# Three-layer graph attention with feed-forward blocks and layer norms

A Trainium2 kernel in raw Bass, and a series of changes to it. Each change is traced through the code, then its result is given.

Each unit is one pair of graphs in one layer, and every engine walks the units two at a time as `Unit(j, c)`, unrolling a lone pair and using `Fori` over a run of pairs whose keys agree. The vector engine forms node dots, masks, row maxima, residuals and statistics; the tensor engine does transposes and matmuls; the scalar engine does exponentials, GELU and the high halves of split operands; gpsimd computes reciprocal standard deviations and affine steps. The units are software-pipelined: while unit u runs its feed-forward chunks, unit u+1 is aggregated and normalised and unit u+2 is scored. Layer outputs go to `x_store`, masks go to `mask_store`, and the last layer adds the original input and normalises once more. All order between engines comes from counting semaphores, and in the loops most wait values are computed from the unit number.

## The inputs

The reference program's inputs, by name, type and shape:

~~~text
x: float32 [32, 256, 256]
adj: int32 [32, 256, 256]
L0_gnn_attn_w: float32 [3, 512]
L0_gnn_attn_b: float32 [3]
L0_gnn_W1: float32 [3, 256, 1024]
L0_gnn_b1: float32 [3, 1024]
L0_gnn_W2: float32 [3, 1024, 256]
L0_gnn_b2: float32 [3, 256]
L0_gnn_g1: float32 [3, 256]
L0_gnn_beta1: float32 [3, 256]
L0_gnn_g2: float32 [3, 256]
L0_gnn_beta2: float32 [3, 256]
~~~

## The kernel

This version passes the check below.

~~~python
from contextlib import ExitStack, nullcontext
import concourse.bass as bass
from concourse import mybir
F32 = mybir.dt.float32
BF16 = mybir.dt.bfloat16
F16 = mybir.dt.float16
I32 = mybir.dt.int32
U8 = mybir.dt.uint8
ALU = mybir.AluOpType
ACT = mybir.ActivationFunctionType
P = 128
EPS = 1e-5
SLOPE = 0.2
MASKED = -3.0e38
LEAST = -3.4e38
class Unit:
    def __init__(self, pair, c):
        self.pair, self.c = pair, c
        self.par = c % 2
        self.half = pair + c // 2
        self.n = 2 * pair + c
    def plus(self, k):
        return Unit(self.pair, self.c + k)
def not_first(w):
    return not (isinstance(w.n, int) and w.n == 0)
def runs(keys, cuts):
    a = 0
    for b in range(1, len(keys) + 1):
        if b == len(keys) or keys[b] != keys[a] or b in cuts:
            yield a, b
            a = b
def over_pairs(eng, a, b):
    return eng.Fori(a, b) if b - a > 1 else nullcontext(a)
def gnn_kernel(nc, x, adj, attn_w, attn_b, W1, b1, W2, b2, g1, beta1, g2, beta2, out):
    B, N, D = x.shape
    L, _, F = W1.shape
    R = N // P
    G = 2
    T = G * R
    TOK = T * P
    KD = D // P
    FC = F // P
    PL = B // G
    U = L * PL
    PAIRS = U // 2
    TD = T * D
    NB1 = 3
    def layer(u):
        return u // PL if 0 <= u < U else None
    x_d = x.rearrange("(u g) (r q) d -> u q g r d", g=G, q=P)
    out_d = out.rearrange("(u g) (r q) d -> u q g r d", g=G, q=P)
    adj_d = adj.rearrange("(u g) (r q) j -> u q g r j", g=G, q=P)
    MASK_BYTES = P * T * N * 2
    mask_store = nc.dram_tensor("mask_store", [PL * MASK_BYTES], U8, kind="Internal").ap()
    with ExitStack() as ctx:
        def sb(name, shape, dt):
            return ctx.enter_context(nc.sbuf_tensor(name, shape, dt))
        def psum(name, shape, dt):
            return ctx.enter_context(nc.psum_tensor(name, shape, dt))
        def sem(name):
            return ctx.enter_context(nc.semaphore(name))
        x_store = sb("x_store", [P, PL * TD], F32)
        w_stage = [x_store[:, l * KD * F:(l + 1) * KD * F] for l in range(2 * L)]
        w1_stage = [w_stage[2 * l].rearrange("p (k f) -> p k f", k=KD) for l in range(L)]
        w2_stage = [w_stage[2 * l + 1].rearrange("p (c d) -> p c d", c=FC) for l in range(L)]
        w1_hi = sb("w1_hi", [P, L, KD, F], BF16)
        w1_lo = sb("w1_lo", [P, L, KD, F], BF16)
        w2_hi = sb("w2_hi", [P, L, FC, D], BF16)
        w2_lo = sb("w2_lo", [P, L, FC, D], BF16)
        g1_col = sb("g1_col", [P, L, KD], F32)
        beta1_col = sb("beta1_col", [P, L, KD], F32)
        b1_col = sb("b1_col", [P, L, FC], F32)
        g1_row = sb("g1_row", [P, L, D], F32)
        shift1_row = sb("shift1_row", [P, L, D], F32)
        g2_row = sb("g2_row", [P, L, D], F32)
        beta2_row = sb("beta2_row", [P, L, D], F32)
        attn_row = sb("attn_row", [P, L, 2 * D], F32)
        attn_b_row = sb("attn_b_row", [P, L], F32)
        ident = sb("ident", [P, P], F32)
        neg_eye = sb("neg_eye", [P, R, N], F32)
        eps_c = sb("eps_c", [P, T], F32)
        mhalf_c = sb("mhalf_c", [P, T], F32)
        x_in = [sb(f"x_in{i}", [P, T, D], F32) for i in range(2)]
        stage = [sb(f"stage{i}", [P, T, D], F32) for i in range(2)]
        adj_in = [s[:].bitcast(I32) for s in stage]
        x0_in, fin = stage
        mask = [sb(f"mask{i}", [P, T, N], BF16) for i in range(2)]
        junk = [sb(f"junk{i}", [P, D], F32) for i in range(2)]
        ty = sb("ty", [P, T, D], F32)
        e1 = sb("e1", [P, T, N], F32)
        e2 = sb("e2", [P, T, N], F32)
        pt_hi = sb("pt_hi", [P, G, R, N], F16)
        pt_lo = sb("pt_lo", [P, G, R, N], F16)
        x_hi = sb("x_hi", [P, T, D], BF16)
        x_lo = sb("x_lo", [P, T, D], BF16)
        nrm = [sb(f"nrm{i}", [P, T, D], F32) for i in range(2)]
        nt_hi = [sb(f"nt_hi{i}", [P, KD, TOK], F16) for i in range(2)]
        nt_lo = [sb(f"nt_lo{i}", [P, KD, TOK], F16) for i in range(2)]
        g_f = [sb(f"g_f{i}", [P, TOK], F32) for i in range(2)]
        g_hi = [sb(f"g_hi{i}", [P, TOK], BF16) for i in range(3)]
        g_lo = [sb(f"g_lo{i}", [P, TOK], BF16) for i in range(3)]
        zb = sb("zb", [P, T, D], F32)
        b2_row = zb[:, 0:L, :]
        dots = sb("dots", [P, 2, T], F32)
        smax = sb("smax", [P, T], F32)
        cb = sb("cb", [P, T], F32)
        zm = sb("zm", [P, T], F32)
        rmax = sb("rmax", [P, T], F32)
        bias1 = sb("bias1", [P, T], F32)
        bias2 = sb("bias2", [P, T], F32)
        den = sb("den", [P, T], F32)
        rden = sb("rden", [P, T], F32)
        bs = [sb(f"bs{i}", [P, T, 6], F32) for i in range(3)]
        mv = [sb(f"mv{i}", [P, T, 2], F32) for i in range(3)]
        rs = [sb(f"rs{i}", [P, T], F32) for i in range(3)]
        ve = [sb(f"ve{i}", [P, T], F32) for i in range(3)]
        marker = sb("marker", [P, 1], F32)
        nmr = sb("nmr", [P, T], F32)
        s_bank = psum("s_bank", [P, G, N], F32)
        xb = psum("xb", [P, 2 * 512], F32)
        f1_bank = [psum(f"f1_bank{i}", [P, TOK], F32) for i in range(NB1)]
        f2_bank = psum("f2_bank", [P, T, D], F32)
        xb_pt = xb[:].rearrange("p (g c i) -> p g c i", g=G, c=R)
        xb_agg = xb[:].rearrange("p (t d) -> p t d", t=T)
        xb_nt = xb[:].rearrange("p (k n) -> p k n", k=KD)
        s_x = [sem(f"s_x{i}") for i in range(2)]
        s_adj = [sem(f"s_adj{i}") for i in range(2)]
        s_mask = [sem(f"s_mask{i}") for i in range(2)]
        s_mstore = [sem(f"s_mstore{i}") for i in range(2)]
        s_xstore = [sem(f"s_xstore{i}") for i in range(2)]
        s_x0 = sem("s_x0in")
        s_out = sem("s_out")
        s_attn_p = sem("s_attn_p")
        s_col = sem("s_col")
        s_row = sem("s_row")
        s_w = [sem(f"s_w{i}") for i in range(2 * L)]
        s_const = sem("s_const")
        s_ident = sem("s_ident")
        s_whi = sem("s_whi")
        s_wlo = sem("s_wlo")
        s_b1ps = sem("s_b1ps")
        s_b1 = sem("s_b1")
        s_shift = sem("s_shift")
        s_dots = sem("s_dots")
        s_conv1 = sem("s_conv1")
        s_conv = sem("s_conv")
        s_sj = sem("s_sj")
        s_smax = sem("s_smax")
        s_bstep = sem("s_bstep")
        s_bias = sem("s_bias")
        s_exp = sem("s_exp")
        s_p = sem("s_p")
        s_rden = sem("s_rden")
        s_pt = sem("s_pt")
        s_pthi = sem("s_pthi")
        s_ptlo = sem("s_ptlo")
        s_xhi = sem("s_xhi")
        s_xlo = sem("s_xlo")
        s_agg = sem("s_agg")
        s_y = sem("s_y")
        s_bn = [sem(f"s_bn{i}") for i in range(3)]
        s_mv = [sem(f"s_mv{i}") for i in range(3)]
        s_ve = [sem(f"s_ve{i}") for i in range(3)]
        s_rs = [sem(f"s_rs{i}") for i in range(3)]
        s_n1 = sem("s_n1")
        s_nt = sem("s_nt")
        s_nthi = sem("s_nthi")
        s_ntlo = sem("s_ntlo")
        s_f1 = sem("s_f1")
        s_gelu = sem("s_gelu")
        s_ghi = sem("s_ghi")
        s_glo = sem("s_glo")
        s_f2 = sem("s_f2")
        s_hb1 = sem("s_hb1")
        s_hb = sem("s_hb")
        s_z = sem("s_z")
        s_n2 = sem("s_n2")
        s_xa1 = sem("s_xa1")
        s_xa = sem("s_xa")
        s_fin = sem("s_fin")
        s_nmr = sem("s_nmr")
        s_norm3 = sem("s_norm3")
        FIN0 = (L - 1) * PL
        CUTS = (1, FIN0 // 2 + 1, FIN0 // 2 + 2)
        def stored_mask(at):
            return mask_store[bass.ds(at, MASK_BYTES)].rearrange("(q b) -> q b", q=P)
        def mask_bytes(w):
            return mask[w.par][:].rearrange("q t d -> q (t d)").bitcast(U8)
        block = ctx.enter_context(nc.Block())
        @block.sync
        def _(sp):
            def load_x(w, l, p):
                if l == 0:
                    src = x_d[p]
                else:
                    sp.wait_ge(s_xstore[w.par], 16 * (w.half - PL // 2 + 1))
                    src = x_store[:, bass.ts(p, TD)].rearrange("q (t d) -> q t d", t=T)
                dst = x_in[w.par][:].rearrange("q (g r) d -> q g r d", g=G) if l == 0 else x_in[w.par][:]
                sp.dma_start(dst, src).then_inc(s_x[w.par], 16)
            def load_adj(w, p):
                dst = adj_in[w.par].rearrange("q (g r) d -> q g r d", g=G)
                sp.dma_start(dst, adj_d[p]).then_inc(s_adj[w.par], 16)
            def load_mask(w, l, at):
                if l == 1:
                    sp.wait_ge(s_mstore[w.par], 16 * (PL // 2))
                sp.wait_ge(s_smax, w.n - 1)
                sp.dma_start(mask_bytes(w), stored_mask(at)).then_inc(s_mask[w.par], 16)
            def row(dst, src, s):
                sp.dma_start(dst, src).then_inc(s, 16)
            u0 = Unit(0, 0)
            load_x(u0, 0, 0)
            row(attn_row[:], attn_w.partition_broadcast(P), s_attn_p)
            row(attn_b_row[:], attn_b.partition_broadcast(P), s_attn_p)
            load_adj(u0, 0)
            load_x(u0.plus(1), 0, 1)
            load_adj(u0.plus(1), 1)
            with nc.allow_non_contiguous_dma(reason="a few parameters, feature on the partition"):
                row(g1_col[:], g1.rearrange("l (k p) -> p l k", p=P), s_col)
                row(beta1_col[:], beta1.rearrange("l (k p) -> p l k", p=P), s_col)
                row(b1_col[:], b1.rearrange("l (c p) -> p l c", p=P), s_col)
            for l in range(L):
                sp.dma_start(w1_stage[l], W1[l].rearrange("(k p) f -> p k f", p=P)).then_inc(s_w[2 * l], 16)
                sp.dma_start(w2_stage[l], W2[l].rearrange("(c p) d -> p c d", p=P)).then_inc(s_w[2 * l + 1], 16)
                if l == 0:
                    row(g1_row[:], g1.partition_broadcast(P), s_row)
                    row(shift1_row[:], beta1.partition_broadcast(P), s_row)
                    row(b2_row, b2.partition_broadcast(P), s_row)
                    row(g2_row[:], g2.partition_broadcast(P), s_row)
                    row(beta2_row[:], beta2.partition_broadcast(P), s_row)
            for k in range(2):
                sp.wait_ge(s_conv, k + 1)
                load_adj(u0.plus(k + 2), k + 2)
            sp.wait_ge(s_y, T)
            load_x(u0.plus(2), 0, 2)
            sp.wait_ge(s_wlo, 2 * L)
            sp.wait_ge(s_whi, 2 * L)
            sp.wait_ge(s_b1ps, 1)
            def step_key(u):
                return (layer(u - 1), layer(u + 3), layer(u + 4), layer(u - 2))
            def step(u, key):
                l_prev, l_x, l_next, l_fin = key
                last = L - 1
                places = {}
                for k, l in ((-1, l_prev), (-2, l_fin), (3, l_x), (4, l_next)):
                    if l is not None:
                        v = u.n + k - PL * l
                        if k == 4 and l > 0:
                            v = v * MASK_BYTES
                        places[k, l] = v if isinstance(v, int) else sp.snap(v)
                def at(k, l):
                    return places[k, l]
                if l_prev == last:
                    v = u.plus(-1)
                    if not (isinstance(v.n, int) and v.n == FIN0):
                        sp.wait_ge(s_fin, v.n - FIN0)
                    sp.dma_start(x0_in[:].rearrange("q (g r) d -> q g r d", g=G), x_d[at(-1, last)])\
                      .then_inc(s_x0, 16)
                elif l_prev is not None:
                    v = u.plus(-1)
                    sp.wait_ge(s_xa, v.n + 1)
                    sp.dma_start(x_store[:, bass.ts(at(-1, l_prev), TD)].rearrange("q (t d) -> q t d", t=T),
                                 zb[:]).then_inc(s_xstore[v.par], 16)
                if l_fin == last:
                    v = u.plus(-2)
                    sp.wait_ge(s_norm3, v.n - FIN0 + 1)
                    sp.dma_start(out_d[at(-2, last)], fin[:].rearrange("q (g r) d -> q g r d", g=G))\
                      .then_inc(s_out, 16)
                if l_x is not None:
                    v = u.plus(3)
                    sp.wait_ge(s_y, T * (v.n - 1))
                    load_x(v, l_x, at(3, l_x))
                if l_next == 0:
                    v = u.plus(4)
                    sp.wait_ge(s_conv, v.n - 1)
                    load_adj(v, at(4, 0))
                elif l_next is not None:
                    load_mask(u.plus(4), l_next, at(4, l_next))
            keys = [(step_key(2 * j), step_key(2 * j + 1)) for j in range(PAIRS + 1)]
            for a, b in runs(keys, CUTS):
                with over_pairs(sp, a, b) as j:
                    for c in range(2):
                        step(Unit(j, c), keys[a][c])
            sp.wait_ge(s_out, 16 * PL)
        @block.tensor
        def _(pe):
            def scores(w):
                pe.wait_ge(s_dots, 2 * T * (w.n + 1))
                pe.wait_ge(s_smax, w.n)
                for t in range(T):
                    mm = pe.transpose(s_bank[:, t // R, (t % R) * P:(t % R + 1) * P],
                                      dots[:, 1, t:t + 1].to_broadcast([P, P]), ident[:])
                mm.then_inc(s_sj, 1)
            def p_transposes(w):
                pe.wait_ge(s_p, T * (w.n + 1))
                pe.wait_ge(s_ntlo, w.n)
                for t in range(T):
                    for c in range(R):
                        mm = pe.transpose(xb_pt[:, t // R, c, (t % R) * P:(t % R + 1) * P],
                                          e1[:, t, c * P:(c + 1) * P], ident[:])
                mm.then_inc(s_pt, 1)
            def aggregate(w):
                pe.wait_ge(s_ptlo, w.n + 1)
                pe.wait_ge(s_xlo, w.n + 1)
                for t in range(T):
                    g, r = t // R, t % R
                    parts = [(a, b, c) for c in range(R) for a, b in ((pt_hi, x_hi), (pt_hi, x_lo), (pt_lo, x_hi))]
                    for i, (a, b, c) in enumerate(parts):
                        mm = pe.matmul(xb_agg[:, t, :], a[:, g, c, r * P:(r + 1) * P], b[:, g * R + c, :],
                                       start=(i == 0), stop=(i == len(parts) - 1))
                    if r == R - 1:
                        mm.then_inc(s_agg, 1)
            def n_transposes(w):
                pe.wait_ge(s_n1, w.n + 1)
                for k in range(KD):
                    for t in range(T):
                        mm = pe.transpose(xb_nt[:, k, t * P:(t + 1) * P],
                                          nrm[w.par][:, t, k * P:(k + 1) * P], ident[:])
                mm.then_inc(s_nt, 1)
            def hidden(u, l, c):
                if c == 0:
                    pe.wait_ge(s_ntlo, u.n + 1)
                pe.wait_ge(s_gelu, FC * u.n + max(0, c - NB1 + 1))
                parts = [(a, b, k) for k in range(KD) for a, b in ((w1_hi, nt_hi), (w1_hi, nt_lo), (w1_lo, nt_hi))]
                for i, (a, b, k) in enumerate(parts):
                    mm = pe.matmul(f1_bank[c % NB1][:], a[:, l, k, c * P:(c + 1) * P], b[u.par][:, k, :],
                                   start=(i == 0), stop=(i == len(parts) - 1))
                mm.then_inc(s_f1, 1)
            def project(u, l, c):
                pe.wait_ge(s_glo, FC * u.n + c + 1)
                if c == 0:
                    pe.wait_ge(s_z, u.n)
                for t in range(T):
                    for i, (a, b) in enumerate(((g_hi, w2_hi), (g_hi, w2_lo), (g_lo, w2_hi))):
                        mm = pe.matmul(f2_bank[:, t, :], a[c % 3][:, t * P:(t + 1) * P], b[:, l, c, :],
                                       start=(c == 0 and i == 0 and t % 2 == 0), stop=(c == FC - 1 and i == 2),
                                       skip_group_check=True)
                mm.then_inc(s_f2, 1)
            pe.wait_ge(s_ident, 1)
            scores(Unit(0, 0))
            scores(Unit(0, 1))
            p_transposes(Unit(0, 0))
            aggregate(Unit(0, 0))
            pe.wait_ge(s_col, 48)
            for l in range(L):
                pe.wait_ge(s_w[2 * l], 16)
                for c in range(FC):
                    for k in range(KD):
                        mm = pe.matmul(f1_bank[0][:, l * FC + c:l * FC + c + 1], w1_stage[l][:, k, c * P:(c + 1) * P],
                                       beta1_col[:, l, k:k + 1], start=(k == 0), stop=(k == KD - 1))
            mm.then_inc(s_b1ps, 1)
            n_transposes(Unit(0, 0))
            pe.wait_ge(s_b1, 1)
            pe.wait_ge(s_wlo, 2 * L)
            pe.wait_ge(s_whi, 2 * L)
            def iteration(u, l, mid, front):
                hidden(u, l, 0)
                hidden(u, l, 1)
                hidden(u, l, 2)
                if mid:
                    p_transposes(u.plus(1))
                project(u, l, 0)
                hidden(u, l, 3)
                project(u, l, 1)
                if mid:
                    aggregate(u.plus(1))
                hidden(u, l, 4)
                project(u, l, 2)
                hidden(u, l, 5)
                if front:
                    scores(u.plus(2))
                project(u, l, 3)
                hidden(u, l, 6)
                if mid:
                    n_transposes(u.plus(1))
                project(u, l, 4)
                hidden(u, l, 7)
                for c in range(5, FC):
                    project(u, l, c)
            keys = [tuple((layer(2 * j + c), layer(2 * j + c + 1) is not None, layer(2 * j + c + 2) is not None)
                          for c in range(2)) for j in range(PAIRS)]
            for a, b in runs(keys, CUTS):
                with over_pairs(pe, a, b) as j:
                    for c in range(2):
                        iteration(Unit(j, c), *keys[a][c])
        @block.scalar
        def _(act):
            def exps(w):
                act.wait_ge(s_bias, w.n + 1)
                act.wait_ge(s_pt, w.n)
                for t in range(T):
                    act.activation(e1[:, t, :], ty[:, t, :], ACT.Exp, bias=bias1[:, t:t + 1]).then_inc(s_exp, 1)
                    act.activation(e2[:, t, :], ty[:, t, :], ACT.Exp, bias=bias2[:, t:t + 1],
                                   scale=SLOPE).then_inc(s_exp, 1)
            def p_high(w):
                act.wait_ge(s_pt, w.n + 1)
                act.wait_ge(s_agg, G * w.n)
                act.activation(pt_hi[:].rearrange("p g c i -> p (g c i)"), xb[:], ACT.Identity).then_inc(s_pthi, 1)
            def x_high(w):
                act.wait_ge(s_x[w.par], 16 * (w.half + 1))
                act.wait_ge(s_agg, G * w.n)
                act.activation(x_hi[:], x_in[w.par][:], ACT.Identity).then_inc(s_xhi, 1)
            def n_high(w):
                act.wait_ge(s_nt, w.n + 1)
                act.activation(nt_hi[w.par][:].rearrange("p k n -> p (k n)"), xb[:], ACT.Identity)\
                   .then_inc(s_nthi, 1)
            def gelu(u, l, c):
                act.wait_ge(s_f1, FC * u.n + c + 1)
                act.wait_ge(s_glo, FC * u.n + max(0, c - 1))
                act.activation(g_f[c % 2][:], f1_bank[c % NB1][:], ACT.Gelu, bias=b1_col[:, l, c:c + 1])\
                   .then_inc(s_gelu, 1)
            def g_high(u, c):
                act.wait_ge(s_gelu, FC * u.n + c + 1)
                act.wait_ge(s_f2, FC * u.n + max(0, c - 2))
                act.activation(g_hi[c % 3][:], g_f[c % 2][:], ACT.Identity).then_inc(s_ghi, 1)
            def store_mask(w):
                act.wait_ge(s_conv, w.n + 1)
                act.dma_start(stored_mask(w.n * MASK_BYTES), mask_bytes(w)).then_inc(s_mstore[w.par], 16)
            def final_norm(w):
                act.wait_ge(s_nmr, w.n - FIN0 + 1)
                for t in range(T):
                    a = act.activation(fin[:, t, :], fin[:, t, :], ACT.Identity, bias=nmr[:, t:t + 1],
                                       scale=rs[2][:, t:t + 1])
                a.then_inc(s_norm3, 1)
            store_mask(Unit(0, 0))
            exps(Unit(0, 0))
            act.wait_ge(s_col, 48)
            act.wait_ge(s_w[0], 16)
            def split_high(l):
                act.wait_ge(s_w[2 * l], 16)
                for k in range(KD):
                    a = act.activation(w1_hi[:, l, k, :], w1_stage[l][:, k, :], ACT.Identity,
                                       scale=g1_col[:, l, k:k + 1])
                a.then_inc(s_whi, 1)
                act.wait_ge(s_w[2 * l + 1], 16)
                act.activation(w2_hi[:, l, :, :], w2_stage[l], ACT.Identity).then_inc(s_whi, 1)
            split_high(0)
            p_high(Unit(0, 0))
            x_high(Unit(0, 0))
            split_high(1)
            store_mask(Unit(0, 1))
            exps(Unit(0, 1))
            split_high(2)
            n_high(Unit(0, 0))
            def iteration(u, l, mid, l_front, fin_):
                gelu(u, l, 0)
                g_high(u, 0)
                gelu(u, l, 1)
                g_high(u, 1)
                if mid:
                    p_high(u.plus(1))
                gelu(u, l, 2)
                g_high(u, 2)
                if mid:
                    x_high(u.plus(1))
                gelu(u, l, 3)
                g_high(u, 3)
                if fin_:
                    final_norm(u.plus(-2))
                for c in range(4, FC):
                    gelu(u, l, c)
                    g_high(u, c)
                    if c == FC - 2 and l_front == 0:
                        store_mask(u.plus(2))
                if mid:
                    n_high(u.plus(1))
                if l_front is not None:
                    exps(u.plus(2))
            act.wait_ge(s_b1, 1)
            keys = [tuple((layer(u), layer(u + 1) is not None, layer(u + 2), layer(u - 2) == L - 1)
                          for u in (2 * j, 2 * j + 1)) for j in range(PAIRS)]
            for a, b in runs(keys, CUTS):
                with over_pairs(act, a, b) as j:
                    for c in range(2):
                        iteration(Unit(j, c), *keys[a][c])
            for k in (-2, -1):
                final_norm(Unit(PAIRS, k))
        @block.vector
        def _(dve):
            def node_dots(w, l):
                dve.wait_ge(s_x[w.par], 16 * (w.half + 1))
                dve.wait_ge(s_sj, w.n)
                dve.wait_ge(s_bias, w.n)
                for s in (1, 0):
                    for t in range(T):
                        i = (1 - s) * T + t
                        dve.wait_ge(s_dots, 2 * T * w.n + max(0, i - 1))
                        dve.scalar_tensor_tensor(junk[t % 2][:], x_in[w.par][:, t, :], 1.0,
                                                     attn_row[:, l, s * D:(s + 1) * D], ALU.mult, ALU.mult,
                                                     accum_out=dots[:, s, t:t + 1]).then_inc(s_dots, 1)
            def make_mask(w):
                dve.wait_ge(s_adj[w.par], 16 * (w.half + 1))
                if not_first(w):
                    dve.wait_ge(s_smax, w.n - 1)
                dve.wait_ge(s_mstore[w.par], 16 * w.half)
                eye = neg_eye[:].rearrange("p r n -> p (r n)")
                for g in range(G):
                    v = dve.tensor_tensor(mask[w.par][:, g * R:(g + 1) * R, :].rearrange("p r n -> p (r n)"),
                                          adj_in[w.par][:, g * R:(g + 1) * R, :].rearrange("p r n -> p (r n)"),
                                          eye, ALU.is_le)
                v.then_inc(s_conv1, 1)
                dve.wait_ge(s_conv1, w.n + 1)
                m = mask[w.par][:].rearrange("p t n -> p (t n)")
                dve.tensor_scalar(m, m, MASKED, None, ALU.mult).then_inc(s_conv, 1)
            def row_max(w, l):
                dve.wait_ge(s_sj, w.n + 1)
                if l == 0:
                    dve.wait_ge(s_conv, w.n + 1)
                else:
                    dve.wait_ge(s_mask[w.par], 16 * (w.half - PL // 2 + 1))
                dve.wait_ge(s_dots, 2 * T * (w.n + 1))
                dve.wait_ge(s_exp, 2 * T * w.n)
                dve.wait_ge(s_n1, w.n)
                dve.tensor_scalar(cb[:], dots[:, 0, :], attn_b_row[:, l:l + 1], None, ALU.add).then_inc(s_bstep, 1)
                for t in range(T):
                    v = dve.tensor_tensor_reduce(ty[:, t, :], s_bank[:, t // R, :], mask[w.par][:, t, :], 1.0,
                                                 LEAST, ALU.add, ALU.max, smax[:, t:t + 1])
                v.then_inc(s_smax, 1)
                dve.wait_ge(s_smax, w.n + 1)
                dve.wait_ge(s_bstep, 3 * w.n + 1)
                dve.tensor_tensor(zm[:], smax[:], cb[:], ALU.add).then_inc(s_bstep, 1)
                dve.wait_ge(s_bstep, 3 * w.n + 2)
                dve.scalar_tensor_tensor(rmax[:], zm[:], SLOPE, zm[:], ALU.mult, ALU.max).then_inc(s_bstep, 1)
                dve.wait_ge(s_bstep, 3 * w.n + 3)
                dve.tensor_tensor(bias1[:], cb[:], rmax[:], ALU.subtract)
                dve.scalar_tensor_tensor(bias2[:], cb[:], SLOPE, rmax[:], ALU.mult, ALU.subtract).then_inc(s_bias, 1)
            def combine(w):
                for t in range(T):
                    dve.wait_ge(s_exp, 2 * T * w.n + 2 * t + 2)
                    dve.scalar_tensor_tensor(e1[:, t, :], e1[:, t, :], 1.0, e2[:, t, :], ALU.mult, ALU.max,
                                             accum_out=den[:, t:t + 1]).then_inc(s_p, 1)
                dve.wait_ge(s_p, T * (w.n + 1))
                dve.reciprocal(rden[:], den[:]).then_inc(s_rden, 1)
            def p_low(w):
                dve.wait_ge(s_pthi, w.n + 1)
                dve.tensor_tensor(pt_lo[:].rearrange("p g c i -> p (g c i)"), xb[:],
                                  pt_hi[:].rearrange("p g c i -> p (g c i)"), ALU.subtract).then_inc(s_ptlo, 1)
            def x_low(w):
                dve.wait_ge(s_xhi, w.n + 1)
                dve.tensor_tensor(x_lo[:], x_in[w.par][:], x_hi[:], ALU.subtract).then_inc(s_xlo, 1)
            def residual(w):
                dve.wait_ge(s_rden, w.n + 1)
                for t in range(T):
                    if t % R == 0:
                        dve.wait_ge(s_agg, G * w.n + t // R + 1)
                    dve.scalar_tensor_tensor(ty[:, t, :], xb_agg[:, t, :], rden[:, t:t + 1], x_in[w.par][:, t, :],
                                             ALU.mult, ALU.add).then_inc(s_y, 1)
            def statistics(i, src, k, ready, per):
                dve.wait_ge(s_mv[i], k)
                dve.wait_ge((s_n1, s_n2, s_nmr)[i], k)
                for t in range(T):
                    dve.wait_ge(ready, per * k + (t + 1 if per > 1 else 1))
                    dve.bn_stats(bs[i][:, t, :], src[:, t, :]).then_inc(s_bn[i], 1)
                for t in range(T):
                    if t == 0:
                        dve.wait_ge(s_bn[i], T * (k + 1))
                        dve.memset(marker[:], 0.0)
                    v = dve.bn_aggr(mv[i][:, t, :], bs[i][:, t, :])
                v.then_inc(s_mv[i], 1)
            def normalise1(w):
                dve.wait_ge(s_rs[0], w.n + 1)
                if not_first(w):
                    dve.wait_ge(s_z, w.n - 1)
                for t in range(T):
                    v = dve.tensor_scalar(nrm[w.par][:, t, :], ty[:, t, :], mv[0][:, t, 0:1], rs[0][:, t:t + 1],
                                          ALU.subtract, ALU.mult)
                v.then_inc(s_n1, 1)
            def n_low(w):
                dve.wait_ge(s_nthi, w.n + 1)
                dve.tensor_tensor(nt_lo[w.par][:].rearrange("p k n -> p (k n)"), xb[:],
                                  nt_hi[w.par][:].rearrange("p k n -> p (k n)"), ALU.subtract).then_inc(s_ntlo, 1)
            def gl(u, c):
                dve.wait_ge(s_ghi, FC * u.n + c + 1)
                dve.tensor_tensor(g_lo[c % 3][:], g_f[c % 2][:], g_hi[c % 3][:], ALU.subtract).then_inc(s_glo, 1)
            def add_ff(w, prev_last):
                dve.wait_ge(s_f2, FC * (w.n + 1))
                dve.wait_ge(s_hb, w.n + 1)
                if prev_last:
                    dve.wait_ge(s_fin, w.n - FIN0)
                else:
                    v = w.plus(-1)
                    dve.wait_ge(s_xstore[v.par], 16 * (v.half + 1))
                dve.tensor_tensor(zb[:], f2_bank[:], nrm[w.par][:], ALU.add).then_inc(s_z, 1)
            def normalise2(w):
                dve.wait_ge(s_rs[1], w.n + 1)
                for t in range(T):
                    v = dve.tensor_scalar(zb[:, t, :], zb[:, t, :], mv[1][:, t, 0:1], rs[1][:, t:t + 1],
                                          ALU.subtract, ALU.mult)
                v.then_inc(s_n2, 1)
            def final_shift(w):
                dve.wait_ge(s_rs[2], w.n - FIN0 + 1)
                dve.scalar_tensor_tensor(nmr[:], mv[2][:, :, 0], -1.0, rs[2][:], ALU.mult, ALU.mult)\
                   .then_inc(s_nmr, 1)
            def split_low(l):
                dve.wait_ge(s_whi, 2 * l + 1)
                for k in range(KD):
                    v = dve.scalar_tensor_tensor(w1_lo[:, l, k, :], w1_stage[l][:, k, :], g1_col[:, l, k:k + 1],
                                                 w1_hi[:, l, k, :], ALU.mult, ALU.subtract)
                v.then_inc(s_wlo, 1)
                dve.wait_ge(s_whi, 2 * l + 2)
                dve.tensor_tensor(w2_lo[:, l, :, :], w2_stage[l], w2_hi[:, l, :, :], ALU.subtract)\
                   .then_inc(s_wlo, 1)
            dve.wait_ge(s_attn_p, 32)
            dve.wait_ge(s_const, 4)
            w0, w1 = Unit(0, 0), Unit(0, 1)
            node_dots(w0, 0)
            make_mask(w0)
            row_max(w0, 0)
            node_dots(w1, 0)
            make_mask(w1)
            combine(w0)
            split_low(0)
            p_low(w0)
            x_low(w0)
            residual(w0)
            statistics(0, ty, 0, s_y, T)
            dve.wait_ge(s_row, 80)
            dve.tensor_tensor(shift1_row[:], shift1_row[:], b2_row, ALU.add).then_inc(s_shift, 1)
            normalise1(w0)
            row_max(w1, 0)
            split_low(1)
            dve.wait_ge(s_b1ps, 1)
            dve.tensor_tensor(b1_col[:].rearrange("p l c -> p (l c)"), f1_bank[0][:, 0:L * FC],
                              b1_col[:].rearrange("p l c -> p (l c)"), ALU.add).then_inc(s_b1, 1)
            split_low(2)
            n_low(w0)
            def iteration(u, l_front, mid, tail, prev_last, fin_):
                a, b, t = u.plus(1), u.plus(2), u.plus(-1)
                if tail:
                    add_ff(t, prev_last)
                if mid:
                    combine(a)
                if tail:
                    statistics(1, zb, t.n, s_z, 1)
                gl(u, 0)
                if fin_:
                    statistics(2, fin, u.n - 2 - FIN0, s_fin, 1)
                gl(u, 1)
                if mid:
                    p_low(a)
                if tail:
                    normalise2(t)
                gl(u, 2)
                if fin_:
                    final_shift(u.plus(-2))
                if mid:
                    x_low(a)
                gl(u, 3)
                if mid:
                    residual(a)
                    statistics(0, ty, a.n, s_y, T)
                gl(u, 4)
                if l_front is not None:
                    node_dots(b, l_front)
                    if l_front == 0:
                        make_mask(b)
                gl(u, 5)
                if mid:
                    normalise1(a)
                if l_front is not None:
                    row_max(b, l_front)
                gl(u, 6)
                gl(u, 7)
                if mid:
                    n_low(a)
            def key(u):
                return (layer(u + 2), layer(u + 1) is not None, layer(u - 1) is not None,
                        layer(u - 2) == L - 1, layer(u - 2) == L - 1)
            keys = [(key(2 * j), key(2 * j + 1)) for j in range(PAIRS)]
            for a, b in runs(keys, CUTS):
                with over_pairs(dve, a, b) as j:
                    for c in range(2):
                        iteration(Unit(j, c), *keys[a][c])
            end = Unit(PAIRS, 0)
            add_ff(end.plus(-1), True)
            statistics(1, zb, U - 1, s_z, 1)
            statistics(2, fin, U - 2 - FIN0, s_fin, 1)
            normalise2(end.plus(-1))
            final_shift(end.plus(-2))
            statistics(2, fin, U - 1 - FIN0, s_fin, 1)
            final_shift(end.plus(-1))
        @block.gpsimd
        def _(pool):
            def rstd(i, k):
                pool.wait_ge(s_mv[i], k + 1)
                pool.tensor_tensor(ve[i][:], mv[i][:, :, 1], eps_c[:], ALU.add).then_inc(s_ve[i], 1)
                pool.wait_ge(s_ve[i], k + 1)
                pool.tensor_tensor(rs[i][:], ve[i][:], mhalf_c[:], ALU.pow).then_inc(s_rs[i], 1)
            def across(r, l):
                return r[:, l:l + 1, :].to_broadcast([P, T, D])
            def skip_input(u, l):
                b = nrm[u.par][:]
                pool.wait_ge(s_nt, u.n + 1)
                pool.tensor_tensor(b, b, across(g1_row, l), ALU.mult).then_inc(s_hb1, 1)
                pool.wait_ge(s_hb1, u.n + 1)
                pool.tensor_tensor(b, b, across(shift1_row, l), ALU.add).then_inc(s_hb, 1)
            def new_x(w, l):
                pool.wait_ge(s_n2, w.n + 1)
                pool.tensor_tensor(zb[:], zb[:], across(g2_row, l), ALU.mult).then_inc(s_xa1, 1)
                pool.wait_ge(s_xa1, w.n + 1)
                pool.tensor_tensor(zb[:], zb[:], across(beta2_row, l), ALU.add).then_inc(s_xa, 1)
            def final_sum(w):
                pool.wait_ge(s_xa, w.n + 1)
                pool.wait_ge(s_x0, 16 * (w.n - FIN0 + 1))
                pool.wait_ge(s_out, 16 * (w.n - FIN0))
                pool.tensor_tensor(fin[:], zb[:], x0_in[:], ALU.add).then_inc(s_fin, 1)
            pool.memset(ident[:], 1.0)
            pool.memset(neg_eye[:], -1.0)
            pool.memset(eps_c[:], EPS)
            pool.memset(mhalf_c[:], -0.5).then_inc(s_const, 1)
            pool.wait_ge(s_const, 1)
            pool.affine_select(out=ident[:], in_=ident[:], compare_op=ALU.is_equal, fill=0.0, base=0,
                               pattern=[[-1, P]], channel_multiplier=1).then_inc(s_ident, 1)
            for r in range(R):
                v = pool.affine_select(out=neg_eye[:, r, :], in_=neg_eye[:, r, :], compare_op=ALU.is_equal, fill=0.0,
                                       base=r * P, pattern=[[-1, N]], channel_multiplier=1)
            v.then_inc(s_const, 3)
            rstd(0, 0)
            pool.wait_ge(s_row, 80)
            pool.wait_ge(s_shift, 1)
            def iteration(u, l, l_tail, mid, fin_tail, fin_):
                t = u.plus(-1)
                if l_tail is not None:
                    rstd(1, t.n)
                if fin_:
                    rstd(2, u.n - 2 - FIN0)
                if l_tail is not None:
                    new_x(t, l_tail)
                if fin_tail:
                    final_sum(t)
                if mid:
                    rstd(0, u.n + 1)
                if l is not None:
                    skip_input(u, l)
            def key(u):
                return (layer(u), layer(u - 1), layer(u + 1) is not None and layer(u) is not None,
                        layer(u - 1) == L - 1, layer(u - 2) == L - 1)
            keys = [(key(2 * j), key(2 * j + 1)) for j in range(PAIRS + 1)]
            for a, b in runs(keys, CUTS):
                with over_pairs(pool, a, b) as j:
                    for c in range(2):
                        iteration(Unit(j, c), *keys[a][c])
_INS = ['x', 'adj', 'L0_gnn_attn_w', 'L0_gnn_attn_b', 'L0_gnn_W1', 'L0_gnn_b1', 'L0_gnn_W2', 'L0_gnn_b2',
        'L0_gnn_g1', 'L0_gnn_beta1', 'L0_gnn_g2', 'L0_gnn_beta2']
def kernel(**inputs):
    import numpy as _np
    import concourse.bacc as _bacc
    from concourse import mybir as _mybir
    from concourse.bass_utils import run_bass_kernel_spmd as _run
    nc = _bacc.Bacc("TRN2", target_bir_lowering=False, num_devices=1)
    arrays, args = {}, []
    for name in _INS:
        a = _np.ascontiguousarray(inputs[name])
        arrays[f"in_{name}"] = a
        args.append(nc.dram_tensor(f"in_{name}", a.shape, _mybir.dt.from_np(a.dtype), kind="ExternalInput").ap())
    args.append(nc.dram_tensor("out_0", inputs['x'].shape, _mybir.dt.float32, kind="ExternalOutput").ap())
    gnn_kernel(nc, *args)
    r = _run(nc, [arrays], core_ids=[0])
    return r.results[0]["out_0"]
~~~

## The check

Each version is built for the chip and then run in the instruction-level simulator with its race detector on. The run must end, and the outputs must be finite and agree with the reference within bounds. A version can fail by a data race (a PSUM bank conflict among them), a semaphore race, a deadlock, NaN or inf, wrong values, a read of memory that it has not written, or a refusal by the build. The simulator fills memory that was never written with NaN and refuses most reads of bytes that still belong to an earlier tile.

## Change 1, to the kernel above

~~~diff
--- before.py
+++ after.py
@@ -23,10 +23,10 @@
         return Unit(self.pair, self.c + k)
 def not_first(w):
     return not (isinstance(w.n, int) and w.n == 0)
-def runs(keys, cuts):
+def runs(keys):
     a = 0
     for b in range(1, len(keys) + 1):
-        if b == len(keys) or keys[b] != keys[a] or b in cuts:
+        if b == len(keys) or keys[b] != keys[a]:
             yield a, b
             a = b
 def over_pairs(eng, a, b):
@@ -181,7 +181,6 @@
         s_nmr = sem("s_nmr")
         s_norm3 = sem("s_norm3")
         FIN0 = (L - 1) * PL
-        CUTS = (1, FIN0 // 2 + 1, FIN0 // 2 + 2)
         def stored_mask(at):
             return mask_store[bass.ds(at, MASK_BYTES)].rearrange("(q b) -> q b", q=P)
         def mask_bytes(w):
@@ -276,7 +275,7 @@
                 elif l_next is not None:
                     load_mask(u.plus(4), l_next, at(4, l_next))
             keys = [(step_key(2 * j), step_key(2 * j + 1)) for j in range(PAIRS + 1)]
-            for a, b in runs(keys, CUTS):
+            for a, b in runs(keys):
                 with over_pairs(sp, a, b) as j:
                     for c in range(2):
                         step(Unit(j, c), keys[a][c])
@@ -378,7 +377,7 @@
                     project(u, l, c)
             keys = [tuple((layer(2 * j + c), layer(2 * j + c + 1) is not None, layer(2 * j + c + 2) is not None)
                           for c in range(2)) for j in range(PAIRS)]
-            for a, b in runs(keys, CUTS):
+            for a, b in runs(keys):
                 with over_pairs(pe, a, b) as j:
                     for c in range(2):
                         iteration(Unit(j, c), *keys[a][c])
@@ -468,7 +467,7 @@
             act.wait_ge(s_b1, 1)
             keys = [tuple((layer(u), layer(u + 1) is not None, layer(u + 2), layer(u - 2) == L - 1)
                           for u in (2 * j, 2 * j + 1)) for j in range(PAIRS)]
-            for a, b in runs(keys, CUTS):
+            for a, b in runs(keys):
                 with over_pairs(act, a, b) as j:
                     for c in range(2):
                         iteration(Unit(j, c), *keys[a][c])
@@ -545,8 +544,6 @@
                     dve.scalar_tensor_tensor(ty[:, t, :], xb_agg[:, t, :], rden[:, t:t + 1], x_in[w.par][:, t, :],
                                              ALU.mult, ALU.add).then_inc(s_y, 1)
             def statistics(i, src, k, ready, per):
-                dve.wait_ge(s_mv[i], k)
-                dve.wait_ge((s_n1, s_n2, s_nmr)[i], k)
                 for t in range(T):
                     dve.wait_ge(ready, per * k + (t + 1 if per > 1 else 1))
                     dve.bn_stats(bs[i][:, t, :], src[:, t, :]).then_inc(s_bn[i], 1)
@@ -558,8 +555,6 @@
                 v.then_inc(s_mv[i], 1)
             def normalise1(w):
                 dve.wait_ge(s_rs[0], w.n + 1)
-                if not_first(w):
-                    dve.wait_ge(s_z, w.n - 1)
                 for t in range(T):
                     v = dve.tensor_scalar(nrm[w.par][:, t, :], ty[:, t, :], mv[0][:, t, 0:1], rs[0][:, t:t + 1],
                                           ALU.subtract, ALU.mult)
@@ -666,7 +661,7 @@
                 return (layer(u + 2), layer(u + 1) is not None, layer(u - 1) is not None,
                         layer(u - 2) == L - 1, layer(u - 2) == L - 1)
             keys = [(key(2 * j), key(2 * j + 1)) for j in range(PAIRS)]
-            for a, b in runs(keys, CUTS):
+            for a, b in runs(keys):
                 with over_pairs(dve, a, b) as j:
                     for c in range(2):
                         iteration(Unit(j, c), *keys[a][c])
@@ -735,7 +730,7 @@
                 return (layer(u), layer(u - 1), layer(u + 1) is not None and layer(u) is not None,
                         layer(u - 1) == L - 1, layer(u - 2) == L - 1)
             keys = [(key(2 * j), key(2 * j + 1)) for j in range(PAIRS + 1)]
-            for a, b in runs(keys, CUTS):
+            for a, b in runs(keys):
                 with over_pairs(pool, a, b) as j:
                     for c in range(2):
                         iteration(Unit(j, c), *keys[a][c])
~~~

The change drops `CUTS`, so `runs` splits loops only where keys differ, and removes the `s_mv`, `s_n1`/`s_n2`/`s_nmr` and `s_z` waits from `statistics` and `normalise1`. Two things are to be checked: whether each merged `Fori` range computes correct indices and wait counts for every pair, and whether the remaining waits order overwrites of `bs`, `mv` and `nrm` after all earlier accesses.

Indices and counts in a loop body come from `Unit(j, c)` with `n` = 2 * j + c; layers and branches come from the key, apart from two guards on the unit number that only skip a wait, so equal keys give one valid body. Tensor pairs 0 and 1 share `(0, True, True)`, scalar pairs `(0, True, 0, False)`; at `j` = 0 `pe.wait_ge(s_z, u.n)` asks for 0. On the other engines `layer(u - 1)` sets pair 0 apart. Final statistics start at pair `FIN0 // 2 + 1`, where `u.n - 2 - FIN0` is 0.

Before use k of `statistics`, the vector engine has passed `s_rs[i]` at k in `normalise1`, `normalise2` or `final_shift`. `rstd` raises that only after `s_mv[i]` reached k and `mv` was read, so the old `bn_aggr` is finished with `bs`.

The vector reads of `mv` are closed by `s_nthi` in `n_low` (through `s_n1`), by `s_xstore` or `s_fin` in `add_ff` (through `s_n2`), and by `s_fin` in `statistics` (through `s_out`, `s_norm3`, `s_nmr`). For `nrm`, `add_ff(t, prev_last)` waits for `s_hb`, and `statistics(1, zb, t.n, s_z, 1)` waits for `s_z` at `u.n`, the deleted count.

Verdict: it passes the check.

Result: the version passed the check.

## Change 2, on top of change 1

This one passes the check and is taken as given; later changes start from it.

~~~diff
--- before.py
+++ after.py
@@ -544,6 +544,8 @@
                     dve.scalar_tensor_tensor(ty[:, t, :], xb_agg[:, t, :], rden[:, t:t + 1], x_in[w.par][:, t, :],
                                              ALU.mult, ALU.add).then_inc(s_y, 1)
             def statistics(i, src, k, ready, per):
+                dve.wait_ge(s_mv[i], k)
+                dve.wait_ge((s_n1, s_n2, s_nmr)[i], k)
                 for t in range(T):
                     dve.wait_ge(ready, per * k + (t + 1 if per > 1 else 1))
                     dve.bn_stats(bs[i][:, t, :], src[:, t, :]).then_inc(s_bn[i], 1)
@@ -555,6 +557,8 @@
                 v.then_inc(s_mv[i], 1)
             def normalise1(w):
                 dve.wait_ge(s_rs[0], w.n + 1)
+                if not_first(w):
+                    dve.wait_ge(s_z, w.n - 1)
                 for t in range(T):
                     v = dve.tensor_scalar(nrm[w.par][:, t, :], ty[:, t, :], mv[0][:, t, 0:1], rs[0][:, t:t + 1],
                                           ALU.subtract, ALU.mult)
~~~

## Change 3, on top of change 2

~~~diff
--- before.py
+++ after.py
@@ -544,8 +544,6 @@
                     dve.scalar_tensor_tensor(ty[:, t, :], xb_agg[:, t, :], rden[:, t:t + 1], x_in[w.par][:, t, :],
                                              ALU.mult, ALU.add).then_inc(s_y, 1)
             def statistics(i, src, k, ready, per):
-                dve.wait_ge(s_mv[i], k)
-                dve.wait_ge((s_n1, s_n2, s_nmr)[i], k)
                 for t in range(T):
                     dve.wait_ge(ready, per * k + (t + 1 if per > 1 else 1))
                     dve.bn_stats(bs[i][:, t, :], src[:, t, :]).then_inc(s_bn[i], 1)
~~~

The change removes from `statistics` the two opening waits, on `s_mv[i]` and on `s_n1`, `s_n2` or `s_nmr`, and keeps the `s_z` wait in `normalise1`. Two things are to be checked: whether `bn_stats` overwrites `bs[i]` only after the previous `bn_aggr` has finished, and whether `bn_aggr` overwrites `mv[i]` only after `rstd` and `normalise1`, `normalise2` or `final_shift` have read it.

`bs[i]` is written by `bn_stats` and read by `bn_aggr`, whose last call raises `s_mv[i]`; VectorE's queue is strict FIFO by the Trainium skill's PSUM page, so that increment stands for all four. `rstd` waits for `s_mv[i]` at k before raising `s_rs[i]` to k. `normalise1`, `normalise2` and `final_shift` each wait for that count, and each precedes use k of `statistics`. The earlier `bn_aggr` has finished before `bn_stats` overwrites `bs[i]`.

`rstd` reads `mv[i]` in the add that raises `s_ve[i]`, ahead of the `pow` raising `s_rs[i]`, so the same wait closes the gpsimd read. For i = 0, `n_low` waits for `s_nthi` at k, behind `s_nt`, which `n_transposes` raises after `s_n1` reached k. For i = 1, `add_ff` waits for `s_xstore` or `s_fin`, both behind `s_xa`, which `new_x` raises after `s_n2` reached k. For i = 2, `statistics` waits for `s_fin` at k + 1; `final_sum` first waited for `s_out` at 16 * k, behind `s_norm3` at k and `s_nmr` at k. Every reader of `mv[i]` is done before `bn_aggr` writes.

Verdict: it passes the check.

Result: the version passed the check.

## Change 4, on top of change 2

~~~diff
--- before.py
+++ after.py
@@ -557,8 +557,6 @@
                 v.then_inc(s_mv[i], 1)
             def normalise1(w):
                 dve.wait_ge(s_rs[0], w.n + 1)
-                if not_first(w):
-                    dve.wait_ge(s_z, w.n - 1)
                 for t in range(T):
                     v = dve.tensor_scalar(nrm[w.par][:, t, :], ty[:, t, :], mv[0][:, t, 0:1], rs[0][:, t:t + 1],
                                           ALU.subtract, ALU.mult)
~~~

The change removes the guarded wait on `s_z` from `normalise1` and keeps both opening waits in `statistics`. Two things are to be checked: whether the read of `nrm[w.par]` by `add_ff` two units earlier is known complete before `normalise1` writes that buffer, and whether `n_transposes` and `skip_input` of that earlier unit are also ordered before the write by the remaining waits.

In iteration u, `normalise1(a)` writes `nrm[w.par]` for unit `u.n` + 1; the buffer last held unit `u.n` - 1, which is `t`. `add_ff(t, prev_last)` reads it at the head of the same iteration and ends in `.then_inc(s_z, 1)`, one increment per unit, bringing `s_z` to `u.n`. Then `statistics(1, zb, t.n, s_z, 1)`, with `per` = 1 and k = `u.n` - 1, waits for `ready` at `u.n`. That equals the deleted `w.n - 1`, and it is passed before `gl(u, 0)`, ahead of `normalise1(a)`. At `u.n` = 0 there is no `t`, and unit 1 is the first user of `nrm[1]`; the prologue's unit 0 is the first user of `nrm[0]`.

`n_transposes` of `t` raises `s_nt` on its last transpose, and the Trainium skill's TensorE page says matmuls complete in program order. `skip_input` waits for `s_nt` at `u.n + 1` of its own unit, multiplies in place, waits for `s_hb1`, adds in place and raises `s_hb`. `add_ff` waits for `s_hb` at `w.n + 1` before its own read. All three users of the old contents have finished before the new write.

Verdict: it passes the check.

Result: the version passed the check.
